# A change to a kernel

A Trainium2 kernel in Tile. Each change is traced through the code before it is run; then its result is given, and at the end why.

## The inputs

From the reference program:

~~~python
kernel_name = 'mk_gnn_preln_d1_gnn_r16_5f8bbf'
~~~

The reference program's inputs, by name, type and shape:

~~~text
x: float32 [6250, 256]
src: int32 [100000]
dst: int32 [100000]
L0_gnn_W1_self: float32 [256, 512]
L0_gnn_W1_neigh: float32 [256, 512]
L0_gnn_b1: float32 [512]
L0_gnn_W2_pool: float32 [512, 512]
L0_gnn_b2_pool: float32 [512]
L0_gnn_W2_self: float32 [512, 512]
L0_gnn_W2_neigh: float32 [512, 512]
L0_gnn_b2: float32 [512]
L0_gnn_W3_neigh: float32 [512, 512]
L0_gnn_b3: float32 [512]
L0_gnn_W4_self: float32 [512, 512]
L0_gnn_W4_neigh: float32 [512, 512]
L0_gnn_b4: float32 [512]
L0_gnn_W_fc: float32 [512, 256]
L0_gnn_b_fc: float32 [256]
~~~

## The kernel

This version passes the check below. Parts that the changes do not touch are left out, as marked.

~~~python
import math
from contextlib import ExitStack, nullcontext
import concourse.bass as bass
import concourse.tile as tile
from concourse import mybir
from concourse.masks import make_identity
from concourse._compat import with_exitstack
F32 = mybir.dt.float32
BF16 = mybir.dt.bfloat16
F16 = mybir.dt.float16
F8 = mybir.dt.float8e4
F32R = mybir.dt.float32r
# ... lines 13 to 16 left out
PSUM = bass.MemoryType.PSUM
DRAM = bass.MemoryType.DRAM
P = 128
EPS = 1e-5
PAD = 8191
G = 4
# ... lines 23 to 29 stand in the diff
EARLY_AT = 310
def _edges_below(n, E, N):
# ... lines 32 to 64 left out
):
    nc = tc.nc
    N, FI = x.shape
    E = src.shape[0]
    FH = W1_self.shape[1]
    FO = W_fc.shape[1]
    NT = (N + P - 1) // P
    NFULL = N // P
    NREM = N - NFULL * P
    NP = NT * P
    T = (E + P - 1) // P
    EP = T * P
    KI = FI // P
    KH = FH // P
    LG = 7
# ... lines 80 to 90 left out
    JC = g_of[HUB[0]][0] * G // P
# ... lines 92 to 96 left out
    for d in range(NT):
        m, s = _edges_below(d * P, E, N)
        m1, s1 = _edges_below((d + 1) * P, E, N)
        lo, hi = max(0.0, m - s) if d else 0.0, m1 + s1
        bl = [b for b in range(NB) if offs[b + 1] > lo and (offs[b] < hi or b == 0)]
        if d == NT - 1 and NB - 1 not in bl:
# ... lines 103 to 114 stand in the diff
    nrow = 0
    for w0, w1_ in ((0, NW1), (NW1, NW)):
        for k in range(k_of[w0]):
            n = sum(1 for w in range(w0, w1_) if k_of[w] > k)
            spans.append((nrow, w0, n, k))
            for i in range(n):
                row_of[w0 + i, k] = nrow + i
            nrow += n
        nrow += -nrow % P
    RB = nrow // P
# ... lines 125 to 131 stand in the diff
    tab_a = dram.tile([H4, P, NT, P // 2], BF16, name="tab_a")
    xq = dram.tile([NP, FO], F32, name="xq")
    assert all(tb % 2 == 0 for tb in BLOCKS)
# ... lines 135 to 143 left out
    stash_k = dram.tile([P, 3, RB * P], F32, name="stash_k")
# ... lines 145 to 163 left out
    ident_b = const.tile([P, P], BF16, name="ident_b")
    nc.vector.tensor_copy(ident_b, ident)
    ident_r = const.tile([P, P], F32R, name="ident_r")
# ... lines 167 to 171 left out
    iota_b = const.tile([P, P], BF16, name="iota_bf")
    nc.gpsimd.iota(iota_b, pattern=[[1, P]], base=0, channel_multiplier=0,
                   allow_small_or_imprecise_dtypes=True)
    iota_w = const.tile([P, NT * WIN], F16, name="iota_w")
    nc.gpsimd.iota(iota_w, pattern=[[1, NT * WIN]], base=0, channel_multiplier=0,
                   allow_small_or_imprecise_dtypes=True)
    pidx = const.tile([P, 1], F32, name="pidxf")
    nc.gpsimd.iota(pidx, pattern=[[0, 1]], base=0, channel_multiplier=1,
                   allow_small_or_imprecise_dtypes=True)
    one = const.tile([P, 1], F32, name="onef")
    nc.vector.memset(one, 1.0)
    root = const.tile([P, 1], F32, name="root")
    nc.scalar.activation(root, one, AF.Sqrt)
# ... lines 185 to 191 stand in the diff
    npair = sum(g1 - g0 + 1 for g0, g1 in g_of)
    M = const.tile([P, npair], F32, name="M")
    m_at = []
    at = 0
# ... lines 196 to 205 left out
    def bank(pool, tag, name, shape=None, bufs=None):
        t = pool.tile([P, FH], F32, tag=one_tag.get(id(pool), tag), name=name, **({"bufs": bufs} if bufs else {}))
        if shape is None:
            return t
        n = math.prod(shape)
# ... lines 211 to 217 stand in the diff
            nc.scalar.dma_start(wl, w[m * P : (m + 1) * P, :])
            wT = wp.tile([P, k_n, P], F32, name="wT", bufs=1)
            pt = bank(pst, "pt", "pt_w", (k_n, P))
            for k in range(k_n):
                nc.tensor.transpose(pt[:, k, :], wl[:, k * P : (k + 1) * P], ident)
            for _ in range(lag):
                yield
            nc.scalar.copy(wT, pt)
            pm = bank(psm, "pm", "pm_w", (rhs.shape[2],))
            for k in range(k_n):
                nc.tensor.matmul(pm, wT[:, k, :], rhs[:, k, :],
# ... lines 229 to 235 stand in the diff
        for k in range(KH):
            nc.tensor.matmul(pm, b[:, k : k + 1].to_broadcast([P, P]), rhs[:, k, :],
                             start=(k == 0), stop=(k == KH - 1))
        nc.scalar.copy(put, pm)
# ... lines 240 to 256 left out
    def halves(v, F, put):
        hi, lo = put[:, :F], put[:, F:]
        nc.scalar.copy(hi, v)
        nc.vector.tensor_sub(lo, v, hi.bitcast(F32))
    def merged(*lists):
        keyed = [((i + 1.0) / len(l), n, i, f) for n, l in enumerate(lists)
                 for i, f in enumerate(l)]
        return [f for _, _, _, f in sorted(keyed, key=lambda v: v[:3])]
# ... lines 265 to 285 stand in the diff
                    if k == 0:
                        hold[0] = bank(psb, "pb", "pb", (NT * WIN,))
                    nc.tensor.matmul(hold[0], hots[0], hots[1], start=(k == 0),
                                     stop=(k == k_of[w] - 1))
                    if k == k_of[w] - 1:
                        c = (w % WT) * WIN
                        nc.vector.tensor_reduce(most[:, w : w + 1], hold[0], AX.X, ALU.max)
                        nc.scalar.copy(A[:, :, c : c + WIN],
                                       hold[0].rearrange("p (s c) -> p s c", c=WIN),
                                       saturate=True)
                        if w % WT == WT - 1:
# ... lines 297 to 324 stand in the diff
                    held["pb"] = bank(psb, "pb", "pb", (2 * NT, WIN2))
                pb = held["pb"]
                nc.tensor.matmul(pb[:, i * NT : (i + 1) * NT, :].rearrange("p s c -> p (s c)"),
                                 held["hs", v // 4][:, v % 4, :], held.pop(("hm", v)),
                                 start=True, stop=True)
                def copy(pb=pb):
                    c = (v - 1) * WIN2
                    nc.scalar.copy(
                        A[:, :, c : c + 2 * WIN2].rearrange("p s (i c) -> p i s c", c=WIN2),
                        pb.rearrange("p (i s) c -> p i s c", s=NT), saturate=True)
                    if v == WT2 - 1:
# ... lines 336 to 342 stand in the diff
                if i == 1:
                    for f in copies[:2]:
# ... lines 345 to 351 left out
    LOOK = 4
    class Hub:
        def __init__(self, work=(), look=LOOK):
# ... lines 355 to 369 left out
        def rest(self):
            at = set(self.hot_at[: self.hot])
            return [(None if i in at else w[0], w[1])
                    for i, w in enumerate(self.work) if i >= self.done]
        def advance(self, to):
            while self.done < min(to, len(self.work)):
# ... lines 376 to 380 left out
                self.work[self.done][1]()
                self.done += 1
    ended = []
# ... lines 384 to 392 stand in the diff
        hot = {}
        pair = []
# ... lines 395 to 406 stand in the diff
        for j in range(j0, j0 + ahead):
            one_hot(j)
        for g in range(g_of[h][0], NG):
            pg = bank(psg, "pg", "pg", (2 * F if wide else F + counts,))
            n = min(G, T - g * G)
            for k in range(n):
                j = g * G + k
                X = ring[:, j % deep, :]
                gather(j)
                if j + ahead < T:
# ... lines 417 to 423 stand in the diff
                        start=(k == 0 and part == 2), stop=(k == n - 1 and part == 1),
                    )
                if counts and j == T - 1:
                    ended.append(mm)
                del hot[j]
                at = j - j0 + 1
                if at > wait:
                    hub.advance(before + math.ceil((len(hub.work) - before) * (at - wait)
                                                   / (T - j0 - wait - rest)))
# ... lines 433 to 442 left out
            for d in range(h, NT):
# ... lines 444 to 447 left out
                for half in (pg[:, :F], pg[:, F:]) if wide else (pg,):
                    if d not in acc:
                        acc[d] = pool.tile([P, F + counts], F32, name="acc", bufs=3)
# ... lines 451 to 456 left out
        while aside:
            for _ in aside.pop(0):
                pass
        for t in [t for t, _ in pair] + list(todo):
# ... lines 461 to 467 stand in the diff
                hold[0] = bank(psd, "pd", "pd", (2 * F if wide else F + extra,))
            a = block(s)
# ... lines 470 to 476 stand in the diff
                if s == own:
                    nc.tensor.matmul(hold[0], ident_r if s in halved else ident_b,
                                     z[:, part * F : (part + 1) * F], start=first, stop=False)
                nc.tensor.matmul(hold[0][:, : F + c], a, z[:, part * F : (part + 1) * F + c],
                                 start=(first and s != own),
                                 stop=(s == ss[-1] and part == order[-1]))
            if s == ss[-1]:
                done(hold[0])
        return [lambda s=s: run(s) for s in ss]
    G2 = 2
    upto2 = ctx.enter_context(ExitStack())
    ahead = upto2.enter_context(tc.tile_pool(name="ahead", bufs=1, side="right"))
    xpool = upto2.enter_context(tc.tile_pool(name="xrows", bufs=3, side="right"))
# ... lines 490 to 503 left out
    def segments():
        dstI, dstF, eqf = scratch(T, I32), scratch(T), scratch(T)
        flen, fhalf = (ahead.tile([P, 1], F32, name=n) for n in ("flenf", "fhalf"))
        flenI = ahead.tile([P, 1], I32, name="flenI")
        for b, tb in enumerate(BLOCKS):
            t0 = offs[b] // P
            for flat, put in ((sflat, srcI), (dflat, dstI)):
                tc.keep_in_program_order(nc.sync.dma_start(
                    put[:, t0 : t0 + tb],
                    flat[offs[b] : offs[b + 1]].rearrange("(p t) -> p t", t=tb),
                ))
        for _ in range(60):
            yield 1
        nc.vector.tensor_copy(dstF, dstI)
        nc.vector.tensor_tensor(same[:, 1:], dstF[:, 1:], dstF[:, : T - 1], op=ALU.is_equal)
        yield 1
        for b, tb in enumerate(BLOCKS):
            t0 = offs[b] // P
            sl_ = slice(t0, t0 + tb)
            nc.vector.memset(same[:, t0 : t0 + 1], 0.0)
            nc.vector.tensor_copy(rows_df[:, b : b + 1], dstF[:, t0 : t0 + 1])
            nc.vector.tensor_copy(rows_dl[:, b : b + 1], dstF[:, t0 + tb - 1 : t0 + tb])
            nc.vector.tensor_scalar(eqf[:, sl_], dstF[:, sl_], rows_df[:, b : b + 1], None,
                                    op0=ALU.is_equal)
            nc.vector.tensor_reduce(flen, eqf[:, sl_], AX.X, ALU.add)
            nc.vector.tensor_scalar(flen, flen, -1.0, None, op0=ALU.add)
            kept_row(b, flen, flenI, fhalf)
            nc.vector.tensor_scalar(flen, flen, float(P), float(run_at[b]), op0=ALU.mult,
                                    op1=ALU.add)
            nc.vector.tensor_add(fixI[:, b : b + 1], flen, pidx)
# ... lines 534 to 544 stand in the diff
    Wb = w1pool.tile([P, KI, FH], F32, name="Wb")
# ... lines 546 to 554 stand in the diff
    part0 = 8
    made = Hub(build(0, As[0], (sk1, mk1, 0), bpool, psb1, part0))
    with ExitStack() as pro:
        pst = pro.enter_context(tc.tile_pool(name="pst0", bufs=3, space=PSUM))
        psm = pro.enter_context(tc.tile_pool(name="psm0", bufs=3, space=PSUM))
        ep = pro.enter_context(tc.tile_pool(name="turn", bufs=1))
        lp = pro.enter_context(tc.tile_pool(name="fln", bufs=2))
        xts = []
        groups = [(i0, min(3, NT - i0)) for i0 in range(0, NT, 3)]
        def load_x(g):
            i0, n = groups[g]
            xt = lp.tile([P, 3, FI], F32, name="xt", bufs=5)[:, :n, :]
# ... lines 567 to 583 left out
        rS = ep.tile([P, JR - JC, P], I32, name="rS")
        nc.scalar.dma_start(rS, sflat[JC * P * P : EX].rearrange("(c p e) -> p c e", p=P, e=P))
# ... lines 586 to 592 stand in the diff
            for c in range(LG):
                nc.vector.bn_stats(sts[c], xts[g][:, c, :])
                if c == 0:
# ... lines 596 to 602 stand in the diff
            nc.scalar.activation(sd, sd, AF.Sqrt)
            norms[g] = mv, sd
# ... lines 605 to 609 left out
        def scaled(g):
            i0, LG = groups[g]
            xt = xts[g]
            mv, rs = norms.pop(g)
            nb = lp.tile([P, 3], F32, name="nb", bufs=3)[:, :LG]
            nc.vector.scalar_tensor_tensor(nb, mv[:, :, 0], -1.0, rs, op0=ALU.mult, op1=ALU.mult)
# ... lines 616 to 635 stand in the diff
        nc.vector.memset(later, float(T))
        for r, w0, n, k in spans:
            nc.gpsimd.iota(win_of[:, r : r + n], pattern=[[1, n]], base=w0,
                           channel_multiplier=0, allow_small_or_imprecise_dtypes=True)
# ... lines 640 to 646 left out
        def select(c):
            nc.vector.tensor_scalar(sel[c], win_of[:, sel_at[c] : sel_at[c] + sel[c].shape[1]],
                                    float(-c * P), pidx, op0=ALU.add, op1=ALU.is_equal)
        ones_b = ep.tile([P, 1], BF16, name="ones_b")
# ... lines 651 to 657 stand in the diff
                           channel_multiplier=wn, allow_small_or_imprecise_dtypes=True)
        cF = ep.tile([P, NC], F32, name="cF")
        cI = ep.tile([P, NC], I32, name="cI")
# ... lines 661 to 671 left out
        within = ep.tile([P, NC], F32, name="within")
# ... lines 673 to 729 left out
        skR = ep.tile([P, RB * P - RB1], F32, name="skf")
        mkR = ep.tile([P, RB * P - RB1], F32, name="mkf")
# ... lines 732 to 821 left out
        def tail_checks(pool):
            wrong = pool.tile([P, JR, P], BF16, name="wrongf", bufs=1)
            for c in range(JR):
                nc.vector.tensor_tensor(wrong[:, c, :], rD[:, c, :], rN[:, c, :], op=ALU.is_gt)
                yield 1
            nc.vector.tensor_reduce(bad[:, 0:1], wrong, AX.XY, ALU.max)
            yield 1
            far = wrong[:, : JR - JC, :]
            for c in range(JR - JC):
                nc.vector.tensor_tensor(
                    far[:, c, :].rearrange("p (g k) -> p g k", k=G),
                    d3[:, c, :].rearrange("p (g k) -> p g k", k=G),
                    dB[:, c * P // G : (c + 1) * P // G, None].to_broadcast([P, P // G, G]),
                    op=ALU.subtract,
                )
                yield 1
            nc.vector.tensor_scalar(dT, dT, float(NP), None, op0=ALU.is_lt)
            yield 1
            lo = g_of[H1][0] * G - JC * P
            for c in range(JR - JC):
                nc.vector.scalar_tensor_tensor(far[:, c, :], far[:, c, :], float(P), d3[:, c, :],
                                               op0=ALU.is_ge, op1=ALU.mult)
                yield 1
            nc.vector.tensor_reduce(bad[:, 2:3], far.rearrange("p c e -> p (c e)")[:, lo:],
                                    AX.X, ALU.max)
            yield 1
        w2p = ep.tile([P, KH, FH], F32, name="w2pf")
        b1c = ep.tile([P, KH], F32, name="b1c")
        b2p = ep.tile([P, FH], F32, name="b2pf")
        def later_loads():
            for t, v in ((w2p, W2_pool.rearrange("(k p) f -> p k f", p=P)),
                         (b1c, b1.rearrange("(k p) -> p k", p=P)),
                         (b2p, b2_pool.rearrange("(o f) -> o f", o=1).to_broadcast([P, FH]))):
                tc.keep_in_program_order(nc.scalar.dma_start(t, v))
# ... lines 856 to 863 stand in the diff
        W1 = RB1 // P
        def rows_of_dst(g):
# ... lines 866 to 904 left out
                check_room()
            elif g == 14:
# ... lines 907 to 914 stand in the diff
            stats(0)
            select(0)
            inverse(0)
            stats(1, lambda: scaled(0))
            for d in range(H1, NT):
# ... lines 920 to 922 left out
                for k in range(4):
                    tc.keep_in_program_order(nc.gpsimd.memset(lim[:, k, d : d + 1], float(ends[k])))
            chunks_at()
            for g in range(len(groups)):
# ... lines 927 to 944 stand in the diff
    with ExitStack() as on:
        pst = on.enter_context(tc.tile_pool(name="pst1", bufs=1, space=PSUM))
        psm = on.enter_context(tc.tile_pool(name="psm1", bufs=1, space=PSUM))
        psg = on.enter_context(tc.tile_pool(name="psg1", bufs=2, space=PSUM))
# ... lines 949 to 965 stand in the diff
                yield 1
                yield 1
                ph = bank(psm, "pm", "pm_o")
                for k in range(KI):
# ... lines 970 to 977 stand in the diff
            r = rmean[:, d : d + 1]
            nc.vector.tensor_copy(deg[:, d : d + 1], acc[:, FI : FI + 1])
            nc.vector.tensor_scalar_max(r, acc[:, FI : FI + 1], 1.0)
# ... lines 981 to 985 left out
            nc.scalar.activation(m1, acc[:, :FI], AF.Copy, scale=r)
            yield 1
            yield 1
# ... lines 989 to 1000 stand in the diff
            nc.scalar.copy(th[:, h0:, :], pt[:, h0:, :])
            nc.sync.dma_start(tab_t[d][:, h0 * P :].rearrange("p (k n) -> p k n", n=P),
                              th[:, h0:, :])
# ... lines 1004 to 1007 left out
            ph = bank(psm, "pm", "pm_hp")
# ... lines 1009 to 1014 left out
            with behind(ended):
                for k in range(KI):
# ... lines 1017 to 1037 stand in the diff
            return pool.tile([P, w], dt, name="nr%d" % next(names), bufs=1)
        names = iter(range(99))
# ... lines 1040 to 1043 left out
        nc.gpsimd.iota(diff, pattern=[[1, P]], base=0, channel_multiplier=-1,
                       allow_small_or_imprecise_dtypes=True)
# ... lines 1046 to 1125 left out
    span3 = upto3.enter_context(tc.tile_pool(name="span3", bufs=1))
# ... lines 1127 to 1139 left out
    KEPT = EARLY[0]
# ... lines 1141 to 1143 left out
    with tc.tile_pool(name="fl2c", bufs=1) as ck, ExitStack() as late:
        pst = psm = late.enter_context(tc.tile_pool(name="pst2", bufs=3, space=PSUM))
        one_tag[id(pst)] = "pw"
        psd = late.enter_context(tc.tile_pool(name="psd2", bufs=2, space=PSUM))
        psb = late.enter_context(tc.tile_pool(name="psb2", bufs=2, space=PSUM))
        psr = late.enter_context(tc.tile_pool(name="psr2", bufs=1, space=PSUM))
        usA = ck.tile([P, KI, FH], F32, name="usA")
        usB = ck.tile([P, KI, FH], F32, name="usB")
        un = ck.tile([P, KH, FH], F32, name="unf")
        skR = ck.tile([P, RB * P - RB1], F32, name="skR")
        mkR = ck.tile([P, RB * P - RB1], F32, name="mkR")
# ... lines 1155 to 1158 left out
        xmore = late.enter_context(tc.tile_pool(name="xrows2", bufs=3))
        def chains():
            for b in range(NB):
                rows = bank(pst, "pt", "rowsf", (2, P))
# ... lines 1163 to 1175 left out
        def products2(wp):
            wfc = weights[:, 14 * FH : 16 * FH].rearrange("p (k f) -> p k f", k=KH)
            nc.scalar.dma_start(wfc, W_fc.rearrange("(k p) f -> p k f", p=P))
            b1c, b2c, b3c, b4c = (load_col(wp, b, f"col{i}")
                                  for i, b in enumerate((b1, b2, b3, b4)))
            bfc = load_row(wp, b_fc, FO, "bfcf")
            B4, V, us = (weights[:, i * KH * FH : (i + 1) * KH * FH].rearrange("p (k f) -> p k f", k=KH)
# ... lines 1183 to 1197 stand in the diff
            yield from bias_rows(psm, b3c, B4, qrow, b2r)
            nc.vector.tensor_add(qrow[:, :FO], qrow[:, :FO], b4r)
        wk = late.enter_context(tc.tile_pool(name="fl2", bufs=2))
# ... lines 1201 to 1256 left out
        def total(d, b):
# ... lines 1258 to 1426 left out
        def widened(got):
            if 1 not in got:
                got[1] = early_pool[0].tile([P, BATCH, P], F32R, name="aw", bufs=4)
                nc.scalar.copy(got[1], got[0])
# ... lines 1431 to 1454 left out
        todo = []
# ... lines 1456 to 1461 left out
        copies = []
        first = [w for d in range(H1, H4)
                 for w in build_narrow(d, (skR, mkR, RB1), npool, psb, copies)]
        hub = Hub(first, 12)
# ... lines 1466 to 1474 left out
        at = 0
        for b in reversed(range(NB)):
# ... lines 1477 to 1479 left out
            for s0 in range(0, tb, G2):
                X = (xmore if at // G2 % 2 else xpool).tile([P, G2, FH], F32, name="X2")
                for k in range(G2):
# ... lines 1483 to 1509 left out
                    if at == MADE_AT:
# ... lines 1511 to 1515 left out
                        split_pool.append(
                            top.enter_context(tc.tile_pool(name="split3", bufs=1)))
# ... lines 1518 to 1575 left out
        wide = {}
        most_wide = max([s1 - s0 for _, s0, s1 in chunks if widen(s0)])
        def widened(i):
            if i < len(chunks) and widen(chunks[i][1]):
                n = chunks[i][2] - chunks[i][1]
                wide[i] = wide_pool.tile([P, most_wide, P], F32R, name="af", bufs=ahead + 2)
                nc.scalar.copy(wide[i][:, :n, :], got[i][:, :n, :])
# ... lines 1583 to 1602 left out
    with ExitStack() as on:
        psd = on.enter_context(tc.tile_pool(name="psd3", bufs=2, space=PSUM))
        psg = on.enter_context(tc.tile_pool(name="psg3", bufs=3, space=PSUM))
        psm = on.enter_context(tc.tile_pool(name="psm3", bufs=2, space=PSUM))
        one_tag[id(psm)] = "pm"
        zk = on.enter_context(tc.tile_pool(name="fz4", bufs=1, side="right"))
# ... lines 1609 to 1612 left out
        for s0, s1 in z4_kept:
            zt = zk.tile([P, s1 - s0, 2 * FO], F32R, name=f"zt{s0}", bufs=1)
            Z4.update({s: zt[:, s - s0, :] for s in range(s0, s1)})
        with tc.tile_pool(name="fl3", bufs=2) as wk:
# ... lines 1617 to 1665 left out
            sums(wk, psg, tab_r, FH, srcE, keyE, jb, H3, done3, 11, Hub(work), wait=14, todo=todo,
# ... lines 1667 to 1669 left out
        with tc.tile_pool(name="fl4", bufs=2) as wk:
# ... lines 1671 to 1711 left out
            sums(wk, psg, tab_s, FO, srcE, keyE, jb, H4, done4, 14, hub, wait=4, todo=todo,
# ... lines 1713 to 1738 left out
    N, FI = x.shape
    E = src.shape[0]
    FH = W1_self.shape[1]
    FO = W_fc.shape[1]
    NT = (N + P - 1) // P
# ... lines 1744 to 1750 left out
    KI = FI // P
    KH = FH // P
    LG = 7
    assert NT % LG == 0 and FO == FI and 2 * FO == FH and 0 < ELAST <= T
    KEY_BITS = PAD_DST.bit_length()
    const = ctx.enter_context(tc.tile_pool(name="const", bufs=1))
    dram = ctx.enter_context(tc.tile_pool(name="dram", bufs=1, space=DRAM))
    pst = ctx.enter_context(tc.tile_pool(name="pst", bufs=2, space=PSUM))
    psm = ctx.enter_context(tc.tile_pool(name="psm", bufs=4, space=PSUM))
# ... lines 1760 to 1777 left out
    nc.gpsimd.iota(diff, pattern=[[1, P]], base=0, channel_multiplier=-1,
                   allow_small_or_imprecise_dtypes=True)
    before = const.tile([P, P], F32, name="before")
    nc.vector.tensor_scalar(before, diff, 0.0, None, op0=ALU.is_gt)
    pidx = const.tile([P, 1], F32, name="pidx")
    nc.gpsimd.iota(pidx, pattern=[[0, 1]], base=0, channel_multiplier=1,
                   allow_small_or_imprecise_dtypes=True)
# ... lines 1785 to 1816 left out
        pw = psh.tile([P, 1], F32, tag="ph", name="pw")
        nc.tensor.matmul(pw, ones, nwrong, start=True, stop=True)
        passF = ep.tile([P, 1], F32, name="passF")
        nc.vector.tensor_scalar(passF, pw, 1.0, float(KEY_BITS), op0=ALU.min, op1=ALU.mult)
# ... lines 1821 to 1836 left out
                pp = psh.tile([P, 2], F32, tag="ph", name="pp")
# ... lines 1838 to 1881 left out
        part = ep.tile([P, T], I32, name="part")
# ... lines 1883 to 1894 left out
        rows = pst.tile([P, 2, P], F32, tag="pt", name="rows")
# ... lines 1896 to 1933 left out
    w2p = load_w(wbig, W2_pool, KH, FH, "w2p")
    us = wbig.tile([P, KH, FH], F32, name="us")
# ... lines 1936 to 1938 left out
    hpool = gather1.enter_context(tc.tile_pool(name="hp", bufs=2))
    with tc.tile_pool(name="ln", bufs=3) as lp:
        for g in range(NT // LG):
            xt = lp.tile([P, LG, FI], F32, name="xt")
# ... lines 1943 to 1976 left out
    def aggregate(xp, table, run, F, G, op, beside=None):
# ... lines 1978 to 1980 left out
            X = xp.tile([P, G, F], F32, name="X")
# ... lines 1982 to 2008 left out
            pc = psm.tile([P, F], F32, tag="pm", name="pc")
# ... lines 2010 to 2012 left out
                pt = pst.tile([P, F], F32, tag="pt", name="ptc")
# ... lines 2014 to 2035 left out
    def total(pool, run, i, F, bufs=6):
# ... lines 2037 to 2046 left out
        pt = pst.tile([P, k, P], F32, tag="pt", name="pt_" + name)
# ... lines 2048 to 2058 left out
                    pt = pst.tile([P, 4, P], F32, tag="pt", name="pt_h0")
# ... lines 2060 to 2063 left out
                    pm = psm.tile([P, 4, P], F32, tag="pm", name="pm_self")
# ... lines 2065 to 2080 left out
            def product(w, rhs, put):
                for m in range(KH):
                    wl = wp.tile([P, FH], F32, name="wl", bufs=3)
                    nc.scalar.dma_start(wl, w[m * P : (m + 1) * P, :])
                    wT = wp.tile([P, KH, P], F32, name="wT", bufs=2)
                    pt = pst.tile([P, KH, P], F32, tag="pt", name="pt_w")
                    for k in range(KH):
                        nc.tensor.transpose(pt[:, k, :], wl[:, k * P : (k + 1) * P], ident)
                    nc.scalar.copy(wT, pt)
                    f = rhs.shape[2]
                    pm = psm.tile([P, f], F32, tag="pm", name="pm_w")
                    for k in range(KH):
                        nc.tensor.matmul(pm, wT[:, k, :], rhs[:, k, :],
                                         start=(k == 0), stop=(k == KH - 1))
                    nc.scalar.copy(put[:, m, :], pm)
# ... lines 2096 to 2101 left out
            pq = psm.tile([P, FH], F32, tag="pm", name="pq")
            bias_rows(pq, b3c, B4)
            nc.scalar.copy(qrow, pq)
            pb = psm.tile([P, FO], F32, tag="pm", name="pb")
# ... lines 2106 to 2111 left out
            pv = psm.tile([P, FH], F32, tag="pm", name="pv")
# ... lines 2113 to 2116 left out
    HB = 8
    hist = psh.tile([P, NT], F32, tag="ph", name="hist")
# ... lines 2119 to 2133 left out
    iota_b = const.tile([P, P], BF16, name="iota_b")
    nc.gpsimd.iota(iota_b, pattern=[[1, P]], base=0, channel_multiplier=0,
                   allow_small_or_imprecise_dtypes=True)
# ... lines 2137 to 2144 left out
            ps = psh.tile([P, NT], F32, tag="ph", name="ps")
# ... lines 2146 to 2187 left out
            pm = psm.tile([P, KH, P], F32, tag="pm", name="pm_h1")
# ... lines 2189 to 2194 left out
            ph = psm.tile([P, FH], F32, tag="pm", name="pm_hp")
# ... lines 2196 to 2198 left out
            hp = wk.tile([P, FH], F32, name="hp", bufs=3)
# ... lines 2200 to 2203 left out
        pm = psm.tile([P, FH], F32, tag="pm", name="pm_ps")
# ... lines 2205 to 2214 left out
            pm = psm.tile([P, FH], F32, tag="pm", name="pm_pr")
# ... lines 2216 to 2264 left out
    shape = inputs["x"].shape
# ... lines 2266 to 2270 left out
~~~

## The check

Each version is built for the chip and then run in the instruction-level simulator with its race detector on. The run must end, and the outputs must be finite and agree with the reference within bounds. A version can fail by a data race, a semaphore race, a deadlock, NaN or inf, wrong values, a read of memory that it has not written, or a refusal by the build. The simulator fills memory that was never written with NaN and refuses most reads of bytes that still belong to an earlier tile. Tile gives a tile its slot at its first write; tiles of one tag take their slots in the order in which the code first writes them, while other ready work may be reordered; a deadlock over slots is found when the kernel is built.

## Change 1, to the kernel above

~~~diff
--- before.py
+++ after.py
@@ -23,7 +23,9 @@
 BLOCKS = (52, 100, 220, 180, 130, 100)
 Z_SIGMA = 5.0
 WIN, WIN2 = 8, 4
-HUB = (8, 20, 22)
+HUB = (12, 20, 22)
+WIDE_BUILT = 8
+UP = float(2 ** 20)
 EARLY = (8, 40)
 MADE_AT = 64
 FIRST_AT = 112
@@ -103,12 +105,13 @@
             bl.append(NB - 1)
         b_of.append((bl[0], bl[-1]))
     H1, H3, H4 = HUB
+    HB = WIDE_BUILT
     WT, WT2 = P // WIN, P // WIN2
-    NW1 = WT * H1
-    NW = NW1 + WT2 * (H4 - H1)
+    NW1 = WT * HB
+    NW = NW1 + WT2 * (H4 - HB)
     NC = 5
-    assert H1 <= H3 <= H4 and NW1 == P and NW + 1 <= NC * P
-    first_of = [w * WIN if w < NW1 else H1 * P + (w - NW1) * WIN2 for w in range(NW + 1)]
+    assert HB <= H1 <= H3 <= H4 and NW1 == P and NW + 1 <= NC * P
+    first_of = [w * WIN if w < NW1 else HB * P + (w - NW1) * WIN2 for w in range(NW + 1)]
     k_of = [math.ceil(_edges_between(lo, hi, E, N) / P) for lo, hi in zip(first_of, first_of[1:])]
     assert all(p >= q for p, q in zip(k_of[:NW1], k_of[1:NW1])) and set(k_of[NW1:]) == {1}
     row_of, spans = {}, []
@@ -125,7 +128,7 @@
     assert EX >= E + k_of[0] * P + P
     const = ctx.enter_context(tc.tile_pool(name="fconst", bufs=1))
     dram = ctx.enter_context(tc.tile_pool(name="fdram", bufs=1, space=DRAM))
-    tab_h = dram.tile([NP, 3 * FI + 4], BF16, name="tab_h")
+    tab_h = dram.tile([NP, FI + FI // 2 + 2], F32, name="tab_h")
     tab_t = dram.tile([NT, P, FH], F32, name="tab_t")
     tab_r = dram.tile([NP, 3 * FH], BF16, name="tab_r")
     tab_s = dram.tile([NP, 2 * FO], F32, name="tab_s")
@@ -185,7 +188,7 @@
     first_p = const.tile([P, P], F32, name="first_p")
     nc.vector.tensor_scalar(first_p, pidx.to_broadcast([P, P]), 0.0, None, op0=ALU.is_equal)
     LOOKS = ((0, 13), (13, 25), (25, 37), (37, NT))
-    most = const.tile([P, NW1 + len(LOOKS) * (H4 - H1)], F32, name="most")
+    most = const.tile([P, NW1 + len(LOOKS) * (H4 - HB)], F32, name="most")
     less = const.tile([P, 1], F32, name="less")
     nc.vector.memset(less, -15.0)
     lim = const.tile([1, 4, NT], F32, name="lim")
@@ -211,7 +214,7 @@
         if len(shape) == 1:
             return t[:, :n]
         return t[:, :n].rearrange("p (a b) -> p a b", b=shape[1])
-    def product(wp, pst, psm, w, rhs, put, lag=0):
+    def product(wp, pst, psm, w, rhs, put, lag=0, scale=None):
         k_n = w.shape[1] // P
         for m in range(w.shape[0] // P):
             wl = wp.tile([P, k_n * P], F32, name="wl", bufs=2)
@@ -229,7 +232,10 @@
                                  start=(k == 0), stop=(k == k_n - 1))
             for _ in range(lag):
                 yield
-            nc.scalar.copy(put[:, m, :], pm)
+            if scale is None:
+                nc.scalar.copy(put[:, m, :], pm)
+            else:
+                nc.scalar.activation(put[:, m, :], pm, AF.Copy, scale=scale)
             yield
     def bias_rows(psm, b, rhs, put, *more):
         pm = bank(psm, "pm", "pm_b", (rhs.shape[2],))
@@ -265,21 +271,35 @@
     def build(d, A, keys, pool, psb, shared=None):
         sk, mk, r0 = keys
         work = []
+        total = sum(k_of[d * WT : (d + 1) * WT])
+        four = {}
         for w in range(d * WT, (d + 1) * WT):
             hold = {}
             for k in range(k_of[w]):
                 r = row_of[w, k] - r0
                 hots = {}
                 def hot(r=r, hots=hots, i=len(work)):
-                    hots[0] = pool.tile([P, P], BF16, name="hs", bufs=LOOK + 3)
-                    if shared is not None and i >= shared and i % 2:
+                    if shared is None:
+                        if i % 4 == 0:
+                            four["ht"] = pool.tile([P, 4, P], BF16, name="ht4", bufs=2)
+                            four["hs"] = pool.tile([P, 4, P], BF16, name="hs4", bufs=3)
+                        nc.scalar.activation(four["ht"][:, i % 4, :], iota_b, AF.Abs,
+                                             bias=sk[:, r : r + 1])
+                        hots[0] = four["hs"][:, i % 4, :]
+                        if i % 4 == 3 or i == total - 1:
+                            n = i % 4 + 1
+                            nc.scalar.activation(four["hs"][:, :n, :], four["ht"][:, :n, :],
+                                                 AF.Relu, bias=one, scale=-1.0)
+                    elif i >= shared and i % 2:
+                        hots[0] = pool.tile([P, P], BF16, name="hs", bufs=LOOK + 3)
                         nc.vector.tensor_scalar(hots[0], iota_b, sk[:, r : r + 1], 0.0,
                                                 op0=ALU.add, op1=ALU.is_equal)
                     else:
+                        hots[0] = pool.tile([P, P], BF16, name="hs", bufs=LOOK + 3)
                         t = pool.tile([P, P], BF16, name="ht", bufs=3)
                         nc.scalar.activation(t, iota_b, AF.Abs, bias=sk[:, r : r + 1])
                         nc.scalar.activation(hots[0], t, AF.Relu, bias=one, scale=-1.0)
-                    hots[1] = pool.tile([P, NT * WIN], BF16, name="hm", bufs=LOOK + 3)
+                    hots[1] = bpool.tile([P, NT * WIN], BF16, name="hm", bufs=LOOK + 3)
                     nc.vector.tensor_scalar(hots[1], iota_w, mk[:, r : r + 1], None,
                                             op0=ALU.is_equal)
                 def run(k=k, w=w, hots=hots, hold=hold):
@@ -297,28 +317,31 @@
                             nc.sync.dma_start(tab_a[d], A.bitcast(BF16))
                 work.append((hot, run))
         return work
-    def build_narrow(d, keys, pool, psb, copies):
+    def build_narrow(d, keys, pool, psb, copies, A_of=None):
         sk, mk, r0 = keys
         work = []
         held = {}
         for v in range(WT2):
-            r = row_of[NW1 + (d - H1) * WT2 + v, 0] - r0
+            r = row_of[NW1 + (d - HB) * WT2 + v, 0] - r0
             def hot(r=r, v=v):
                 i = v % 4
                 if i == 0:
-                    held["ht"] = pool.tile([P, 4, P], BF16, name="ht", bufs=2)
+                    held["ht"] = pool.tile([P, 4, P], BF16, name="ht4", bufs=2)
                 nc.scalar.activation(held["ht"][:, i, :], iota_b, AF.Abs, bias=sk[:, r : r + 1])
-                hm = pool.tile([P, NT * WIN2], BF16, name="hm", bufs=16)
+                if A_of is None:
+                    hm = pool.tile([P, NT * WIN2], BF16, name="hm", bufs=16)
+                else:
+                    hm = bpool.tile([P, NT * WIN], BF16, name="hm", bufs=LOOK + 3)[:, : NT * WIN2]
                 nc.vector.tensor_scalar(hm, iota_w[:, : NT * WIN2], mk[:, r : r + 1], None,
                                         op0=ALU.is_equal)
                 held["hm", v] = hm
                 if i == 3:
-                    hs = pool.tile([P, 4, P], BF16, name="hs", bufs=5)
+                    hs = pool.tile([P, 4, P], BF16, name="hs4", bufs=5 if A_of is None else 3)
                     nc.scalar.activation(hs, held["ht"], AF.Relu, bias=one, scale=-1.0)
                     held["hs", v // 4] = hs
             def run(v=v):
                 if v == 0:
-                    held["A"] = pool.tile([P, NT, P], F8, name="A", bufs=2)
+                    held["A"] = pool.tile([P, NT, P], F8, name="A", bufs=2) if A_of is None else A_of
                 A = held["A"]
                 i = v % 2
                 if i == 0:
@@ -336,7 +359,7 @@
                         nc.scalar.dma_start(tab_a[d], A.bitcast(BF16))
                 def look(n):
                     s0, s1 = LOOKS[n]
-                    at = NW1 + len(LOOKS) * (d - H1) + n
+                    at = NW1 + len(LOOKS) * (d - HB) + n
                     many = pool.tile([P, 13, P], F8, name="many", bufs=1)
                     nc.scalar.activation(many[:, : s1 - s0, :], A[:, s0:s1, :], AF.Relu,
                                          bias=less, accum_out=most[:, at : at + 1], saturate=False)
@@ -384,9 +407,10 @@
     def behind(ins):
         return tc.issue_after(ins[0].ins) if ins else nullcontext()
     def sums(pool, psg, table, F, srcT, keyT, jb, h, done, deep, hub, wait=0, counts=0, todo=None, rest=0,
-             wide=False, aside=()):
+             wide=False, aside=(), paired=False):
         W = 3 * F + (counts and counts + 1)
-        ring = (pool.tile([P, deep, 2 * F], F32R, name="ring", bufs=1) if wide else
+        exact = wide or paired
+        ring = (pool.tile([P, deep, table.shape[1]], F32R, name="ring", bufs=1) if exact else
                 pool.tile([P, deep, W], BF16, name="ring", bufs=1))
         acc = {}
         ahead = 6
@@ -395,12 +419,12 @@
         before = hub.done
         j0 = g_of[h][0] * G
         def one_hot(j):
-            hot[j] = pool.tile([P, P], F32R if wide else BF16, name="hot", bufs=ahead + 4)
+            hot[j] = pool.tile([P, P], F32R if exact else BF16, name="hot", bufs=ahead + (3 if paired else 4))
             nc.vector.tensor_scalar(hot[j], iota_b, keyT[:, j - jb : j - jb + 1], None,
                                     op0=ALU.is_equal)
         def gather(j):
             nc.gpsimd.indirect_dma_start(
-                out=ring[:, j % deep, :].bitcast(F32) if wide else ring[:, j % deep, :],
+                out=ring[:, j % deep, :].bitcast(F32) if exact else ring[:, j % deep, :],
                 out_offset=None, in_=table,
                 in_offset=bass.IndirectOffsetOnAxis(ap=srcT[:, j - jb : j - jb + 1], axis=0),
             )
@@ -417,7 +441,13 @@
                     one_hot(j + ahead)
                 if wide:
                     nc.tensor.matmul(pg, hot[j], X, start=(k == 0), stop=(k == n - 1))
-                for part in () if wide else (2, 0, 1):
+                if paired:
+                    nc.tensor.matmul(pg[:, : F + counts], hot[j].bitcast(BF16)[:, 1::2],
+                                     X.bitcast(F16)[:, 2 * F : 3 * F + counts],
+                                     start=(k == 0), stop=False)
+                    mm = nc.tensor.matmul(pg[:, :F], hot[j], X[:, :F], start=False,
+                                          stop=(k == n - 1))
+                for part in () if exact else (2, 0, 1):
                     c = counts if part == 2 else 0
                     mm = nc.tensor.matmul(
                         pg[:, : F + c], hot[j], X[:, part * F : (part + 1) * F + c],
@@ -461,7 +491,7 @@
             for _ in t:
                 pass
         del todo[:]
-    def dense(ss, block, rows, F, psd, done, extra=0, wide=False, own=None, halved=()):
+    def dense(ss, block, rows, F, psd, done, extra=0, wide=False, own=None, halved=(), paired=False):
         hold = {}
         def run(s):
             if s == ss[0]:
@@ -470,7 +500,11 @@
             z = rows(s)
             if wide:
                 nc.tensor.matmul(hold[0], a, z, start=(s == ss[0]), stop=(s == ss[-1]))
-            order = () if wide else (1, 0) if s in halved else (2, 0, 1)
+            if paired:
+                nc.tensor.matmul(hold[0][:, : F + extra], a[1], z[1][:, : F + extra],
+                                 start=(s == ss[0]), stop=False)
+                nc.tensor.matmul(hold[0][:, :F], a[0], z[0], start=False, stop=(s == ss[-1]))
+            order = () if wide or paired else (1, 0) if s in halved else (2, 0, 1)
             for part in order:
                 c = extra if part == 2 else 0
                 first = s == ss[0] and part == order[0]
@@ -534,11 +568,12 @@
             yield 1
     layer1 = ctx.enter_context(ExitStack())
     zpool = layer1.enter_context(tc.tile_pool(name="zpool", bufs=1))
-    Z1 = zpool.tile([P, NT, 3 * FI + 4], BF16, name="Z1")
-    nc.gpsimd.memset(Z1[:, :, 3 * FI :], 1.0)
-    nc.gpsimd.iota(Z1[:, :, 3 * FI + 1], pattern=[[1, NT]], base=0, channel_multiplier=0,
+    Z1h = zpool.tile([P, NT, FI], F32R, name="Z1h")
+    Z1l = zpool.tile([P, NT, FI + 4], F16, name="Z1l")
+    nc.gpsimd.memset(Z1l[:, :, FI:], 1.0)
+    nc.gpsimd.iota(Z1l[:, :, FI + 1], pattern=[[1, NT]], base=0, channel_multiplier=0,
                    allow_small_or_imprecise_dtypes=True)
-    nc.gpsimd.iota(Z1[:, :, 3 * FI + 2], pattern=[[0, NT]], base=0, channel_multiplier=1,
+    nc.gpsimd.iota(Z1l[:, :, FI + 2], pattern=[[0, NT]], base=0, channel_multiplier=1,
                    allow_small_or_imprecise_dtypes=True)
     w1pool = layer1.enter_context(tc.tile_pool(name="w1", bufs=1))
     Wa = w1pool.tile([P, KI, FH], F32, name="Wa")
@@ -546,9 +581,13 @@
     crow = w1pool.tile([P, FH], F32, name="crow")
     srcT = w1pool.tile([P, (JR - JC) * P], I32, name="srcT")
     keyT = w1pool.tile([P, (JR - JC) * P], F32, name="keyT")
-    RB1 = -(-(max(row_of[w, k] for w in range(WT * H1) for k in range(k_of[w])) + 1) // P) * P
+    RB1 = -(-(max(row_of[w, k] for w in range(NW1) for k in range(k_of[w])) + 1) // P) * P
     sk1 = w1pool.tile([P, RB1], F32, name="sk1")
     mk1 = w1pool.tile([P, RB1], F32, name="mk1")
+    NR1 = WT2 * (H1 - HB)
+    assert all(row_of[NW1 + i, 0] == RB1 + i for i in range(NR1))
+    skR1 = w1pool.tile([P, NR1], F32, name="skf1")
+    mkR1 = w1pool.tile([P, NR1], F32, name="mkf1")
     bpool = layer1.enter_context(tc.tile_pool(name="build1", bufs=1))
     psb1 = layer1.enter_context(tc.tile_pool(name="psb1", bufs=2, space=PSUM))
     As = [bpool.tile([P, NT, P], F8, name="A0", bufs=1)]
@@ -586,7 +625,7 @@
         for g in range(3, 5):
             load_x(g)
         norms = {}
-        def stats(g, within=lambda: None, late=lambda: None):
+        def stats(g, within=lambda: None):
             i0, LG = groups[g]
             mv = lp.tile([P, 3, 2], F32, name="mv", bufs=3)[:, :LG, :]
             sts = [lp.tile([P, 6], F32, name="st", bufs=4) for _ in range(LG)]
@@ -596,7 +635,6 @@
                     within()
                 else:
                     nc.vector.bn_aggr(mv[:, c - 1, :], sts[c - 1])
-            late()
             nc.vector.bn_aggr(mv[:, LG - 1, :], sts[LG - 1])
             sd = lp.tile([P, 3], F32, name="sd", bufs=3)[:, :LG]
             nc.vector.tensor_scalar(sd, mv[:, :, 1], EPS, None, op0=ALU.add)
@@ -616,20 +654,15 @@
             for c in range(LG):
                 nc.scalar.activation(xt[:, c, :], xt[:, c, :], AF.Relu,
                                      bias=nb[:, c : c + 1], scale=rs[:, c : c + 1])
-            nc.scalar.copy(Z1[:, i0 : i0 + LG, :FI], xt)
-        def middle(g):
+            nc.scalar.activation(Z1h[:, i0 : i0 + LG, :], xt, AF.Copy, scale=UP)
+        def lower(g):
             i0, LG = groups[g]
-            nc.vector.tensor_sub(xts[g], xts[g], Z1[:, i0 : i0 + LG, :FI])
-            tc.keep_in_program_order(
-                nc.gpsimd.tensor_copy(Z1[:, i0 : i0 + LG, FI : 2 * FI], xts[g]))
-        def lowest(g):
-            i0, LG = groups[g]
-            nc.vector.tensor_sub(Z1[:, i0 : i0 + LG, 2 * FI : 3 * FI], xts[g],
-                                 Z1[:, i0 : i0 + LG, FI : 2 * FI])
-            nc.sync.dma_start(
-                tab_h[i0 * P : (i0 + LG) * P, :].rearrange("(c p) f -> p c f", p=P),
-                Z1[:, i0 : i0 + LG, :],
-            )
+            rows = tab_h[i0 * P : (i0 + LG) * P, :]
+            hi, lo = Z1h[:, i0 : i0 + LG, :], Z1l[:, i0 : i0 + LG, :]
+            nc.vector.scalar_tensor_tensor(lo[:, :, :FI], xts[g], UP, hi.bitcast(F32),
+                                           op0=ALU.mult, op1=ALU.subtract)
+            nc.sync.dma_start(rows[:, :FI].rearrange("(c p) f -> p c f", p=P), hi.bitcast(F32))
+            nc.sync.dma_start(rows[:, FI:].rearrange("(c p) f -> p c f", p=P), lo.bitcast(F32))
         win_of = ep.tile([P, RB * P], F16, name="win_of")
         nc.vector.memset(win_of, -1.0)
         later = ep.tile([1, RB * P], F16, name="later")
@@ -651,7 +684,7 @@
         nc.vector.memset(ones_b, 1.0)
         iota_n = ep.tile([P, NC * P], F16, name="iota_n")
         SN = ep.tile([P, NC, 2], F32, name="SN")
-        for c0, c1, wn, n0 in ((0, 1, WIN, 0), (1, NC, WIN2, H1 * P)):
+        for c0, c1, wn, n0 in ((0, 1, WIN, 0), (1, NC, WIN2, HB * P)):
             nc.gpsimd.iota(iota_n[:, c0 * P : c1 * P], pattern=[[wn, (c1 - c0) * P]], base=n0,
                            channel_multiplier=0, allow_small_or_imprecise_dtypes=True)
             nc.gpsimd.iota(SN[:, c0:c1, 1], pattern=[[wn * P, c1 - c0]], base=n0,
@@ -856,8 +889,8 @@
             tc.keep_in_program_order(nc.sync.dma_start(
                 rN, dflat[1 : EX + 1].rearrange("(c p e) -> p c e", p=P, e=P)))
         def products1():
-            yield from product(ep, pst, psm, W1_self, w2p, Wa, 1)
-            yield from product(ep, pst, psm, W1_neigh, w2p, Wb, 1)
+            yield from product(ep, pst, psm, W1_self, w2p, Wa, 1, 1.0 / UP)
+            yield from product(ep, pst, psm, W1_neigh, w2p, Wb, 1, 1.0 / UP)
             yield from bias_rows(psm, b1c, w2p, crow, b2p)
         steps = products1()
         pas = {}
@@ -907,8 +940,9 @@
                 tile_ofs()
             elif g == 15:
                 window_keys(skR, mkR, WIN2)
-                nc.sync.dma_start(stash_k[:, 0, RB1:], skR)
-                nc.sync.dma_start(stash_k[:, 1, RB1:], mkR)
+                for i, (v, v1) in enumerate(((skR, skR1), (mkR, mkR1))):
+                    nc.sync.dma_start(stash_k[:, i, RB1:], v)
+                    nc.gpsimd.tensor_copy(v1, v[:, :NR1])
             if g >= 13:
                 made.advance(made.done + 2)
         with tc.manual_schedule(engines={mybir.EngineType.DVE}):
@@ -927,18 +961,15 @@
                 if g + 1 < len(groups):
                     inverse(g + 1)
                 if g + 2 < len(groups):
-                    stats(g + 2, lambda: scaled(g + 1), lambda: lowest(g - 1) if g else None)
-                else:
-                    if g + 1 < len(groups):
-                        scaled(g + 1)
-                    lowest(g - 1)
+                    stats(g + 2, lambda: scaled(g + 1))
+                elif g + 1 < len(groups):
+                    scaled(g + 1)
                 if g + 5 - 1 < len(groups) and g:
                     load_x(g + 5 - 1)
-                middle(g)
+                lower(g)
                 if g >= 3:
                     next(steps, None)
                 rows_of_dst(g)
-            lowest(len(groups) - 1)
             for _ in steps:
                 pass
             tail_keys()
@@ -949,17 +980,18 @@
         psd = on.enter_context(tc.tile_pool(name="psd1", bufs=2, space=PSUM))
         wk = on.enter_context(tc.tile_pool(name="fl1", bufs=2))
         def h0_row(s):
-            return Z1[:, s, :]
+            return Z1h[:, s, :], Z1l[:, s, :]
+        def turn_h0(pt, d):
+            for k in range(KI):
+                c = slice(k * P, (k + 1) * P)
+                nc.tensor.matmul(pt[:, k, :], Z1h[:, d, c], ident_r, start=True, stop=False)
+                nc.tensor.matmul(pt[:, k, :], Z1l[:, d, c], ident_b, start=False, stop=True)
         AHEAD = NT - 12
-        own1 = {}
+        tab_o = dram.tile([NT - AHEAD, P, FH], F32, name="tab_o")
         def own_ahead():
             for d in range(AHEAD, NT):
                 pt = bank(pst, "pt", "pt_o", (2 * KI, P))
-                for k in range(KI):
-                    for part in range(3):
-                        c = part * FI + k * P
-                        nc.tensor.matmul(pt[:, k, :], Z1[:, d, c : c + P], ident_b,
-                                         start=(part == 0), stop=(part == 2))
+                turn_h0(pt, d)
                 t = wk.tile([P, KI, P], F32, name="tho", bufs=1)
                 nc.scalar.copy(t, pt[:, :KI, :])
                 nc.sync.dma_start(tab_t[d][:, : KI * P].rearrange("p (k n) -> p k n", n=P), t)
@@ -970,8 +1002,9 @@
                     nc.tensor.matmul(ph, t[:, k, :], Wa[:, k, :], start=(k == 0),
                                      stop=(k == KI - 1))
                     yield 1
-                own1[d] = wk.tile([P, FH], F32, name=f"own{d}", bufs=1)
-                nc.vector.tensor_add(own1[d], ph, crow)
+                own = wk.tile([P, FH], F32, name="own", bufs=1)
+                nc.vector.tensor_add(own, ph, crow)
+                nc.sync.dma_start(tab_o[d - AHEAD], own)
                 yield 1
                 yield 1
         def done1(d, acc):
@@ -989,12 +1022,11 @@
             yield 1
             pt = bank(pst, "pt", "pt_m", (2 * KI, P))
             h0 = KI if d >= AHEAD else 0
+            if h0:
+                own = wk.tile([P, FH], F32, name="own_l", bufs=2)
+                nc.sync.dma_start(own, tab_o[d - AHEAD])
             if not h0:
-                for k in range(KI):
-                    for part in range(3):
-                        c = part * FI + k * P
-                        nc.tensor.matmul(pt[:, k, :], Z1[:, d, c : c + P], ident_b,
-                                         start=(part == 0), stop=(part == 2))
+                turn_h0(pt, d)
             for k in range(KI):
                 nc.tensor.transpose(pt[:, KI + k, :], m1[:, k * P : (k + 1) * P], ident)
             th = wk.tile([P, 2 * KI, P], F32, name="th")
@@ -1017,21 +1049,44 @@
                     nc.tensor.matmul(ph, th[:, KI + k, :], Wb[:, k, :], start=bool(h0 and k == 0),
                                      stop=(k == KI - 1))
             hp = wk.tile([P, FH], F32, name="hpf")
-            nc.vector.tensor_add(hp, ph, own1[d] if h0 else crow)
+            nc.vector.tensor_add(hp, ph, own if h0 else crow)
             nc.scalar.activation(hp, hp, AF.Relu)
             nc.sync.dma_start(tab_p[d * P : (d + 1) * P, :], hp)
         todo = []
         As.append(wk.tile([P, NT, P], F8, name="A1", bufs=1))
-        builds = [None] + [build(d, As[d % 2], (sk1, mk1, 0), bpool, psb1) for d in range(1, H1)]
-        denses = [dense(range(NT), lambda s, A=As[d % 2]: A[:, s, :], h0_row, FI, psd,
-                        lambda acc, d=d: todo.append(done1(d, acc)), extra=3)
+        copies = []
+        def drain():
+            while copies:
+                copies.pop(0)()
+        builds = [None] + [build(d, As[d % 2], (sk1, mk1, 0), wk, psb1) if d < HB else
+                           build_narrow(d, (skR1, mkR1, RB1), wk, psb1, copies, As[d % 2])
+                           + [drain] for d in range(1, H1)]
+        pieces = [(d, s0) for d in range(H1) for s0 in range(0, NT, LG)]
+        wide = {}
+        def widened(i):
+            if i < len(pieces):
+                d, s0 = pieces[i]
+                wide[i] = wk.tile([P, LG, P], F32R, name="af", bufs=3)
+                nc.scalar.copy(wide[i], As[d % 2][:, s0 : s0 + LG, :])
+        def block1(d, s):
+            i = pieces.index((d, s - s % LG))
+            if i == 0 and s == 0:
+                widened(0)
+            if s % LG == (4 if s > NT - LG else 0):
+                widened(i + 1)
+            return wide[i][:, s % LG, :], As[d % 2][:, s, :]
+        denses = [dense(range(NT), lambda s, d=d: block1(d, s), h0_row, FI, psd,
+                        lambda acc, d=d: todo.append(done1(d, acc)), extra=3, paired=True)
                   for d in range(H1)]
         work = []
         for d in range(H1):
-            work += merged(denses[d], builds[d + 1]) if d + 1 < H1 else denses[d]
+            if d + 1 < H1:
+                work += merged(denses[d][:-5], builds[d + 1]) + denses[d][-5:]
+            else:
+                work += denses[d]
         hub = Hub(made.rest() + work)
-        sums(wk, psg, tab_h, FI, srcT, keyT, JC * P, H1, done1, 14, hub, counts=3, todo=todo, rest=24,
-             aside=[own_ahead(), tail_checks(wk), segments()])
+        sums(wk, psg, tab_h, FI, srcT, keyT, JC * P, H1, done1, 13, hub, counts=3, todo=todo, rest=24,
+             paired=True, aside=[own_ahead(), tail_checks(wk), segments()])
     layer1.close()
     def node_rows(pool, psm):
         def t(w=NT, dt=F32):
@@ -1183,15 +1238,15 @@
                          for i in range(3))
             b4r = wp.tile([P, FO], F32, name="b4rf")
             b1r, b2r = (weights[:, (3 * KH + i) * FH : (3 * KH + i + 1) * FH] for i in range(2))
-            def prod(w, rhs, put):
-                return product(wp, pst, psm, w, rhs, put)
+            def prod(w, rhs, put, scale=None):
+                return product(wp, pst, psm, w, rhs, put, scale=scale)
             yield from prod(W4_self, wfc, B4[:, :, :FO])
             yield from prod(W4_neigh, wfc, B4[:, :, FO:])
             yield from prod(W3_neigh, B4, V)
             yield from prod(W2_neigh, V, un)
             yield from prod(W2_self, V, us)
-            yield from prod(W1_self, us, usA)
-            yield from prod(W1_neigh, us, usB)
+            yield from prod(W1_self, us, usA, 1.0 / UP)
+            yield from prod(W1_neigh, us, usB, 1.0 / UP)
             yield from bias_rows(psm, b1c, us, b1r)
             yield from bias_rows(psm, b2c, V, b2r, b1r)
             yield from bias_rows(psm, b4c, wfc, b4r, bfc)
~~~

### Trace

1. Hunks in order.
 - `HUB` 8→12 first, plus `WIDE_BUILT = 8`, `UP = 2**20`.
 - `HB` replaces `H1` in window counts, `first_of` and `most`.
 - `tab_h` becomes F32 `[NP, FI + FI//2 + 2]`.
 - `product` gains `scale`.
 - `build` gains groups of four (tags `ht4`, `hs4`), with `hm` now taken from `bpool` by name.
 - `build_narrow` gains `A_of`.
 - `sums` and `dense` gain `paired`: two matmuls, F32R and F16.
 - `Z1` becomes `Z1h` (F32R) and `Z1l` (F16). `skR1`/`mkR1` are new.
 - `middle`/`lowest` become `lower`. `W1` products are scaled by `1/UP`.
 - `own1` tiles become DRAM `tab_o`.
 - Layer 1 gets `pieces`, `widened`, `block1`, and a new merge of `denses[d]` with `builds[d + 1]`.
 - `usA`/`usB` are scaled by `1/UP`.

2. Shapes. `bank` makes `[P, FH]` F32 for a 2 KiB bank, and `2 * FO == FH`, `FO == FI`; FH = 512 and FI = 256 fit. `LG = 7` and `NT % LG == 0`. `LOOKS` ends in `(37, NT)` and `many` holds 13 blocks, so NT is 42 or 49, and 37 < NT. With `NT - 12` and four looks, 49 is the natural reading.

3. Windows. `NW1 = 16 * 8 = 128`, so `NW1 == P` holds. `NW = 128 + 32 * 14 = 576`, and 577 ≤ 640 holds. `row_of[NW1 + i, 0] == RB1 + i` holds because the first span group is padded by `nrow += -nrow % P` and all narrow `k_of` are 1. `NR1 = 128`. The rows of narrow tile d start at `(d - HB) * 32`, so tiles 8 to 11 sit inside `skR1`. Closed.

4. Row layout. One row is 256 + 128 + 2 = 386 F32. `lo.bitcast(F32)` has 260 / 2 = 130 words, matching `rows[:, FI:]`. In the ring, `X.bitcast(F16)[:, 2 * F : 3 * F + counts]` is elements 512 to 770: byte 1024 onward, where the low half begins, and 259 columns match `pg`. `hot[j].bitcast(BF16)[:, 1::2]` takes the upper halves of 1.0 or 0.0, which are those values in bf16. Closed.

5. Scale. `hi` is `UP * x` rounded to F32R and `lo` is the remainder. Could F16 overflow? With about 12 kept bits, a value of 8 scaled to 2^23 leaves about 2^11, under 65504. The extra columns hold 1, s and p, all exact in F16. `Wa`, `Wb`, `usA`, `usB` carry `1.0 / UP`, while `b1r` and `crow` use unscaled `us` and `w2p`. Closed on the printed readers.

6. `lower(g)` reads `xts[g]` and `Z1h`. For g = 0, `stats(1, lambda: scaled(0))` precedes. For g, `scaled(g + 1)` is written before `lower(g)`. `load_x(g + 4)` takes the slot of `xt` g - 1, whose last reader is `lower(g - 1)` one trip earlier. For the last group, g = 16, `scaled(16)` ran at g = 15 by the `elif`. Closed.

7. Space. `Z1` was 49·772·2 = 75656 bytes; `Z1h` + `Z1l` is 50176 + 25480 = 75656. The ring goes 21616 → 20072, `hot` 2560 → 4608, the twelve `own1` tiles 24576 → `own` and `own_l` 6144, `af` adds 10752, `ht4` 2048, `hs4` 3072, `many` 1664, `skR1`/`mkR1` 1024. The change is about +632 bytes, and `srcT`/`keyT` do not grow as `JC` cannot fall. The whole total cannot be formed. No fault found.

8. PSUM groups. In `paired`, the 259-column matmul opens with `start` and the 256-column one follows with `start=False` in the same bank. In `turn_h0`, k = 1's `start` clears the bank's bits after k = 0's group is finished. The Trainium skill's PSUM page says clearing touches bits, not data, so k = 0's block stays. Closed.

9. Four-groups. `hots[0]` of item i is written only when i % 4 is 3, so three further hots must be emitted before run i. `Hub.advance` is partly left out, so whether `LOOK = 4` counts hots is not printed; no finding rests on it.

10. `tab_o`: `own` is written and stored in `own_ahead`, and read by `own_l` in `done1` for d ≥ 37. The former `own1[d]` lookup demanded a like program order, but only at the add at the end of `done1`, later than the `own_l` load; Tile tracks the DRAM tile. Nothing found.

11. Layer 1 pieces. `pieces` is `(d, s0)` with s0 = 0, 7, ..., 42, so piece i = 7d + s0/7. `block1(0, 0)` calls `widened(0)` and then, as `0 % 7 == 0`, `widened(1)`. At s = 7, `widened(2)`. At s = 35, `widened(6)`, the last piece of tile 0. `made.rest()` comes before `work`, so `As[0]` is complete for all of these.

12. The last piece. The line is `if s % LG == (4 if s > NT - LG else 0)`. Intended effect: inside the last piece, look ahead only at remainder 4, which is s = 46. `denses[d][-5:]` is s = 44 to 48, after every build, so the call at 46 reads a finished next A. What of s = 42 itself? `42 > 49 - 7` is false, so the compared value is 0, and `42 % 7 == 0` is true. So `widened(7)` also runs at s = 42. With NT = 42 the same happens at s = 35; it does not depend on NT.

13. What does `widened(7)` read? Piece 7 is `(1, 0)`: `nc.scalar.copy(wide[i], As[1][:, 0:7, :])`, all 128 columns. s = 42 is in `denses[0][:-5]` (s = 0 to 43), inside the merge with `builds[1]`. Is `builds[1]` finished there? `merged` keys are `(i + 1) / len`. The dense item s = 42 has key 43/44. The last build item has key 1.0, so it always comes later, whatever its length.

14. What does that last item write? `builds[1]` is wide (1 < HB). Its last item is the last k of w = 31, where `c = (w % WT) * WIN = 120`, and only there does `nc.scalar.copy(A[:, :, c : c + WIN], ...)` fill columns 120 to 127. So at s = 42 those columns of `As[1]` have not been written in program order. `As[1]` is `wk.tile([P, NT, P], F8, name="A1", bufs=1)`, new in this phase, with `builds[1]` as its first writer. Could a later writer be ordered ahead? Tile orders these two conflicting accesses by program order, so the copy at s = 42 precedes the write of columns 120 to 127 as a read before a write.

15. Is the value used? At s = 46 `widened(7)` runs again and replaces `wide[7]`, so tile 1 uses the right copy. For d ≥ 1 the early copy reads old columns of an A written two tiles before, which is harmless. For d = 0 the read itself touches bytes no one has written as `A1`, either fresh or left by tiles of the closed prologue pools. The simulator refuses the latter. The result is discarded, so wrong values would not be the sign.

16. Weighing. The layout, scaling and window renumbering close. The certain fault on every schedule is the copy at s = 42 for d = 0, reading columns 120 to 127 of `A1` before their first write. The forecast is a read of memory not yet written or still another tile's. NaN noticed on the way is the nearest alternative.

Verdict before the run: it reads memory that it has not written, or goes out of bounds (chance of passing: 10 in 100).

### Result

The version read memory that it had not written, or went out of bounds.

~~~text
RuntimeError: Attempt to read data for sbuf tensor A1_1377 (id: 291) accessed memory that's potentially conflicting with
  - rS_198 (line 623, id: 59)
~~~

## Trying a fix

Steps 12 to 14 found it: `widened(7)` runs at s = 42 and copies `As[1]` before its last columns are written. The message's A1_1377 is that `A1`; rS_198 (id 59) is the prologue's `rS`, whose old bytes the copy reads. The comparison must include s = 42.

~~~diff
--- before.py
+++ after.py
@@ -1073,5 +1073,5 @@
             if i == 0 and s == 0:
                 widened(0)
-            if s % LG == (4 if s > NT - LG else 0):
+            if s % LG == (4 if s >= NT - LG else 0):
                 widened(i + 1)
             return wide[i][:, s % LG, :], As[d % 2][:, s, :]
~~~

With `>=`, s = 42 compares its remainder 0 with 4 and makes no call. The call at s = 46 lies in `denses[d][-5:]`, after every item of `builds[d + 1]`, so the whole next A is written. `wide[6]` still comes from s = 35, and one `af` tile fewer is taken per tile change. The risk left is a fault hidden behind this one, such as the four-hot groups against `LOOK`, or the numerics of the paired matmuls. Chance of passing: 84 in 100.

The patched version passed the check.

The passing run confirms that the strict comparison set off the refused read. The patch cures the fault by removing that read and its discarded copy, and gives up nothing of the change. Placing s = 42 after the builds, by a longer `denses[d][-5:]`, would also do, with less of each tile's dense work merged with the builds and the discarded copy still made. The run did not measure the paired matmuls' margin, and the patched version was not run on a chip.

## Why change 1 failed

The rule, from the check, is that a tile's bytes are to be read only after that tile has written them; most reads of bytes left by an earlier tile are refused. Before the change layer 1 had no widening copy: each dense item read its own tile's A, already built, and nothing looked ahead into the next one.

By the code, the call at s = 46 rewrites the piece before tile 1 uses it, so the stale copy is discarded; only the checker objects.

The trace in hindsight. Steps 12 to 14 decided it, and the patched version's pass bears them out.

A sentence of step 9 is false. Step 9 says that `hots[0]` of item i is written only when i % 4 is 3, but the code reads `if i % 4 == 3 or i == total - 1:`, so the last item also closes its group, and at most three further hots are needed before run i. No finding rested on it. Step 2's "NT is 42 or 49" rests on inference: `LG = 7` is printed in this function, while the assertion `NT % LG == 0` is printed only in the other one. The strict comparison fails at the first item of the last piece with either value.

Step 9 rested on left-out lines of `advance`; the patched version's pass settles that doubt, and the sums left open in step 7, for the check.

To carry over. When a lookahead copy reads a buffer that interleaved work is still filling, run its trigger condition at the exact boundary index and compare that item's merge position with the last item that writes the buffer.
